# A change to a kernel

A Trainium2 kernel in raw Bass. Each change is traced through the code before it is run; then its result is given, and at the end why.

## The inputs

From the reference program:

~~~python
kernel_name = 'mk_conv_seq_d2_conv_nchw64_fa0c7b'
~~~

The reference program's inputs, by name, type and shape:

~~~text
x: float32 [8, 64, 256, 256]
L0_conv_qkv_w: float32 [64, 192]
L0_conv_qkv_b: float32 [192]
L0_conv_proj_w: float32 [64, 64]
L0_conv_proj_b: float32 [64]
L0_conv_rpb_table: float32 [225, 4]
L0_conv_norm1_g: float32 [64]
L0_conv_norm1_b: float32 [64]
L0_conv_norm2_g: float32 [64]
L0_conv_norm2_b: float32 [64]
L0_conv_ffn_w1: float32 [64, 256]
L0_conv_ffn_b1: float32 [256]
L0_conv_ffn_w2: float32 [256, 64]
L0_conv_ffn_w2_b: float32 [64]
L0_conv_dw_w: float32 [64, 1, 3, 3]
L0_conv_dw_b: float32 [64]
L1_conv_conv_w: float32 [72, 64]
L1_conv_bn_gamma: float32 [72]
L1_conv_bn_beta: float32 [72]
L1_conv_bn_mean: float32 [72]
L1_conv_bn_var: float32 [72]
L1_conv_lamb_l: float32 [64]
L1_conv_lamb_h: float32 [64]
L1_conv_inside_all: float32 [64, 1, 1]
~~~

## The kernel

This version passes the check below. Parts that the changes do not touch are left out, as marked.

~~~python
from contextlib import ExitStack
import concourse.bass as bass
from concourse import mybir
F32 = mybir.dt.float32
BF16 = mybir.dt.bfloat16
F16 = mybir.dt.float16
ALU = mybir.AluOpType
ACT = mybir.ActivationFunctionType
AX = mybir.AxisListType
C = 64
WS = 8
NH = 4
HD = C // NH
HID = 256
IMG = 256
B = 8
PAIRS = B // 2
TILES = IMG // WS
TOK = WS * IMG
NW = IMG // WS
BANK = 512
NCH = TOK // BANK
ROUNDS = NW // 2
LN_EPS = 1e-5
BN_EPS = 1e-5
G = 8
K2 = 9
YROWS = 10 + IMG
Y0 = 9
HC = HID // 128
FLUSH_STEPS = 3 + 2 + 7 + 2 + 2 + 3 + 3
TAPS = [t for t in range(K2) if t != K2 // 2]
PE_TAPS = TAPS[:4]
DVE_TAPS = TAPS[4:]
HALF = WS // 2
CONV_STEPS = 8 + 1 + 8
def halves():
    return ((0, slice(0, 64)), (1, slice(64, 128)))
def bass_window_block(nc, a, out):
    with ExitStack() as ctx:
        def sb(name, shape, dt=F32):
            return ctx.enter_context(nc.sbuf_tensor(name, shape, dt))
        def sem(name):
            return ctx.enter_context(nc.semaphore(name))
        ident = sb("ident", [128, 128])
        ident_bf = sb("ident_bf", [128, 128], BF16)
        centre = sb("centre", [128, 128])
        mean_of = sb("mean_of", [128, 2])
        headmask = sb("headmask", [128, NH])
        gsel = sb("gsel", [G * K2, C])
        kmask = sb("kmask", [G * K2, K2])
        mean_all = sb("mean_all", [128, 128])
        pick_row = sb("pick_row", [96, 16, 128], BF16)
        pick_max = sb("pick_max", [128, NCH, 2, 8, 128], BF16)
        w_u = sb("w_u", [128, NH, 128])
        b_u = sb("b_u", [128, NH])
        w_v = sb("w_v", [128, C])
        w_p = sb("w_p", [128, 2, 2, 128])
        b_p = sb("b_p", [128, 1])
        w_1 = sb("w_1", [128, HID])
        b_1 = sb("b_1", [128, HC])
        w_2 = sb("w_2", [128, HC, C])
        b_y = sb("b_y", [128, 1])
        taps0 = sb("taps0", [128, K2])
        bias_t = sb("bias_t", [128, NH, 64])
        bias_s = sb("bias_s", [128, NH, 64], F16)
        twice = sb("twice", [128, 128], F16)
# ... lines 68 to 80 left out
        lf_k = sb("lf_k", [G * K2, 2, K2])
        taps1 = sb("taps1", [128, K2])
        l1c = sb("l1c", [128, 8])
        const1 = sb("const1", [128, 1])
        half_neg = sb("half_neg", [128, 32])
        x_in = sb("x_in", [128, TOK])
        xb = sb("xb", [128, TOK])
        sq = sb("sq", [128, TOK])
        z1 = sb("z1", [128, NW, 64])
        z_bd = sb("z_bd", [128, NW, 128])
        u = sb("u", [128, NW, NH, 64])
        v = sb("v", [128, NW, 2, 2, 33])
        var = sb("var", [128, 32])
        rstd = sb("rstd", [128, 32])
        rstd3 = sb("rstd3", [128, 96], BF16)
        rstd_t = sb("rstd_t", [96, 128], BF16)
        zero32 = sb("zero32", [128, 32])
        mx = sb("mx", [128, 128], BF16)
        mx_t = sb("mx_t", [128, 128], BF16)
        rsum = sb("rsum", [128, 2, 8])
        o_n = sb("o_n", [128, 2, 128])
        o_t = sb("o_t", [128, 4, 128])
        x1 = sb("x1", [128, WS + 2, IMG + 2])
        z2 = sb("z2", [128, TOK])
        hid = sb("hid", [128, 2, 4, BANK])
        prob = hid[:, 0, :, :]
        f = sb("f", [128, WS + 1, IMG])
        acc = sb("acc", [128, 2])
        tot = sb("tot", [128, 1])
        mean2 = sb("mean2", [128, 2])
        flags = sb("flags", [128, 2])
        y_in = sb("y_in", [128, WS + 2, IMG + 2])
        res = sb("res", [128, WS, IMG])
        y_end = u[:, :, :, :].rearrange("p a b c -> p (a b c)")[:, 0:2 * 10 * 258].rearrange(
            "p (n r w) -> p n r w", n=2, r=10)
        res_end = hid[:, :, :, :].rearrange("p n j t -> p n (j t)").rearrange("p n (r w) -> p n r w", w=IMG)
        diag = sq[:, 0:len(PE_TAPS) * 128].rearrange("p (m c) -> p m c", c=128)
        ps = ctx.enter_context(nc.psum_tensor("ps", [128, 8, BANK], F32))
        stat_bank, proj_bank, s_bank, o_bank, t_bank = 2, 3, 4, 6, 7
        m_bank = stat_bank
        u_banks = (7, 3)
        f_banks = (2, 3, 6, 7)
        y_dram = nc.dram_tensor("y_scratch", [B, C, YROWS, IMG], F32, kind="Internal").ap()
        names = """const_loaded prep_mm prep_ev dve_chain dve_prep bn_root bn_var flush_chain pool_prep ready z_init
            x_loaded ln_mm ln_read squared stats var_ready rstd_ready pool_step rstd_tp rstd_copied
            zbd_ready u_mm u_ready guard_mm guard_max v_mm v_ready max_tp max_copied
            score_mm exp_done pv_mm o_recip o_ready o_tp o_copied proj_mm xb_ready x1_ready f1_mm gelu_done f2_mm
            f_ready conv_step f_shift f_centre y_done y_stored tot_step flush_step flush_done lf_mm lf_act lf_dve
            phase2_ready row_fix y_loaded edge_done tap_first tap_step res_done out_stored
            e_diag e_loaded0 e_loaded1 e_edge0 e_edge1 e_first0 e_first1 e_step0 e_step1 e_mm0 e_mm1
            e_read0 e_read1 e_done0 e_done1 e_stored0 e_stored1""".split()
        S = {n: sem(n) for n in names}
        xv = a["x"].rearrange("b c (i h) w -> b i c (h w)", h=WS)
        ctx.enter_context(nc.allow_non_contiguous_dma(reason="small weights"))
        block = ctx.enter_context(nc.Block())
        QB, PB, G1, B1N, G2, B2N, FB, DB, VB, KB = range(10)
        n_const = [0]
        @block.sync
        def _(sp):
            def ld(dst, src):
                sp.dma_start(dst, src).then_inc(S["const_loaded"], 16)
                n_const[0] += 16
            ld(ident[:], a["c_ident"])
            ld(centre[:], a["c_centre"])
            ld(mean_of[:], a["c_mean"])
            ld(headmask[:], a["c_head"])
            ld(gsel[:], a["c_gsel"])
            ld(kmask[:], a["c_kmask"])
            qkv_b = a["qkv_b"].rearrange("(k c o) -> k c o", k=3, o=1)
            def column(name):
                return a[name].rearrange("(c o) -> c o", o=1)
            for s, h in halves():
                ld(raw_w[h, :], a["qkv_w"])
                ld(raw_p[h, :], a["proj_w"])
                ld(raw_1[h, :], a["ffn_w1"])
                for k, src in ((QB, qkv_b[0]), (KB, qkv_b[1]), (VB, qkv_b[2]), (PB, column("proj_b")),
                               (G1, column("norm1_g")), (B1N, column("norm1_b")), (G2, column("norm2_g")),
                               (B2N, column("norm2_b")), (FB, column("ffn_w2_b")), (DB, column("dw_b"))):
                    ld(cols[h, k:k + 1], src)
                ld(taps0[h, :], a["dw_w"].rearrange("c o i j -> c (o i j)"))
                ld(l1c[h, 0:1], column("lamb_l"))
                ld(l1c[h, 1:2], column("lamb_h"))
                ld(l1c[h, 2:3], a["inside_all"].rearrange("c a b -> c (a b)"))
                ld(conv_w_t[h, :], a["conv_w"].rearrange("g c -> c g"))
            ld(b_1[:], a["ffn_b1"].rearrange("(k p) -> p k", k=HC))
            ld(w_2[:], a["ffn_w2"].rearrange("(k p) c -> p k c", k=HC))
            for k, name in enumerate(("bn_gamma", "bn_beta", "bn_mean", "bn_var")):
                ld(bn[:, k:k + 1], column(name))
            tab = a["rpb_t"]
            for m in range(64):
                r0, c0 = WS - 1 - m // WS, WS - 1 - m % WS
                for s in range(2):
                    src = tab.rearrange("h (r c) -> h r c", c=2 * WS - 1)[:, r0:r0 + WS, c0:c0 + WS]
                    ld(bias_t[64 * s + m:64 * s + m + 1, :, :].rearrange("p h (r c) -> p h r c", c=WS),
                       src.rearrange("(o h) r c -> o h r c", o=1))
            sp.wait_ge(S["z_init"], 1)
            for w in range(2):
                for h2 in range(2):
                    for s in range(2):
                        for hp in range(2):
                            p0 = 64 * w + 32 * hp + 16 * s
                            ld(w_p[p0:p0 + 16, w, h2, 64 * s:64 * s + 64],
                               a["proj_w"][HD * (2 * hp + h2):HD * (2 * hp + h2 + 1), :])
            def load_x(p, i):
                for s, h in halves():
                    sp.dma_start(x_in[h, :], xv[p + PAIRS * s, i, :, :]).then_inc(S["x_loaded"], 16)
            def fix_rows(p):
                sp.wait_ge(S["y_stored"], (p + 1) * 32 * (TILES + 2))
                for s in range(2):
                    yb = y_dram[p + PAIRS * s, :, :, :]
                    sp.dma_start(yb[:, Y0 - 1, :], yb[:, Y0 + 1, :]).then_inc(S["row_fix"], 16)
                    sp.dma_start(yb[:, Y0 + IMG, :], yb[:, Y0 + IMG - 2, :]).then_inc(S["row_fix"], 16)
                sp.wait_ge(S["row_fix"], (p + 1) * 64)
            def load_y(p, i, dst, signal):
                for s, h in halves():
                    sp.dma_start(dst[h, :, 1:257], y_dram[p + PAIRS * s, :, bass.ds(i * WS + Y0 - 1, WS + 2), :]
                                 ).then_inc(S[signal], 16)
            def store_res(p, i, src, signal):
                for s, h in halves():
                    sp.dma_start(out[p + PAIRS * s, :, bass.ds(i * WS, WS), :], src[h, :, :]).then_inc(S[signal], 16)
            def x_after(T, p, i):
                sp.wait_ge(S["xb_ready"], T + 2)
                sp.wait_ge(S["ln_read"], 16 * T + 12)
                load_x(p, i)
            def out_tile(N, p, i, more):
                sp.wait_ge(S["res_done"], N + 1)
                store_res(p, i, res, "out_stored")
                sp.wait_ge(S["out_stored"], 32 * N + 32)
                if more:
                    load_y(p, i + 1, y_in, "y_loaded")
            load_x(0, 0)
            sp.wait_ge(S["xb_ready"], 1)
            sp.wait_ge(S["ln_read"], 4)
            load_x(0, 1)
            with sp.Fori(0, TILES - 2) as i:
                x_after(i, 0, i + 2)
            x_after(TILES - 2, 1, 0)
            x_after(TILES - 1, 1, 1)
            fix_rows(0)
            load_y(0, 0, y_in, "y_loaded")
            with sp.Fori(1, PAIRS - 1) as p:
                with sp.Fori(0, TILES - 2) as i:
                    x_after(p * TILES + i, p, i + 2)
                    out_tile((p - 1) * TILES + i, p - 1, i, True)
# ... lines 225 to 237 left out
            fix_rows(P3)
            sp.wait_ge(S["phase2_ready"], PAIRS)
            for n in range(2):
                load_y(P3, n, y_end[:, n, :, :], f"e_loaded{n}")
            with sp.Fori(0, TILES // 2 - 1) as j:
                for n in range(2):
                    sp.wait_ge(S[f"e_done{n}"], j + 1)
                    store_res(P3, 2 * j + n, res_end[:, n, :, :], f"e_stored{n}")
                    load_y(P3, 2 * j + 2 + n, y_end[:, n, :, :], f"e_loaded{n}")
            for n in range(2):
                sp.wait_ge(S[f"e_done{n}"], TILES // 2)
                store_res(P3, TILES - 2 + n, res_end[:, n, :, :], f"e_stored{n}")
            for n in range(2):
                sp.wait_ge(S[f"e_stored{n}"], 32 * (TILES // 2))
            sp.wait_ge(S["out_stored"], 32 * TILES * P3)
        @block.gpsimd
        def _(pool):
            add, sub = ALU.add, ALU.subtract
            nc.gpsimd.memset(half_neg[:], -0.5).then_inc(S["pool_prep"], 1)
            nc.gpsimd.memset(zero32[:], 0.0).then_inc(S["pool_prep"], 1)
            pool.wait_ge(S["pool_prep"], 2)
            pool.wait_ge(S["bn_var"], 1)
            nc.gpsimd.tensor_tensor(bn[:, 7:8], bn[:, 6:7], half_neg[0:G * K2, 0:1], ALU.pow).then_inc(S["bn_root"], 1)
            pool.wait_ge(S["ready"], 1)
            def root(n):
                tt = nc.gpsimd.tensor_tensor
                pool.wait_ge(S["var_ready"], n)
                tt(rstd[:], var[:], half_neg[:], ALU.pow).then_inc(S["pool_step"], 1)
                pool.wait_ge(S["pool_step"], 5 * n - 4)
                tt(rstd3[:, 0:32], rstd[:], zero32[:], add).then_inc(S["pool_step"], 1)
                pool.wait_ge(S["pool_step"], 5 * n - 3)
                tt(rstd[:], rstd[:], rstd3[:, 0:32], sub).then_inc(S["pool_step"], 1)
                pool.wait_ge(S["pool_step"], 5 * n - 2)
                tt(rstd3[:, 32:64], rstd[:], zero32[:], add).then_inc(S["pool_step"], 1)
                pool.wait_ge(S["pool_step"], 5 * n - 1)
                tt(rstd[:], rstd[:], rstd3[:, 32:64], sub).then_inc(S["pool_step"], 1)
                pool.wait_ge(S["pool_step"], 5 * n)
                tt(rstd3[:, 64:96], rstd[:], zero32[:], add).then_inc(S["rstd_ready"], 1)
            def residual_input(t):
                pool.wait_ge(S["x_loaded"], 32 * t + 32)
                nc.gpsimd.tensor_tensor(xb[:], x_in[:], b_p[:, 0:1].broadcast_to([128, TOK]),
                                        ALU.add).then_inc(S["xb_ready"], 1)
            residual_input(0)
            root(1)
            with pool.Fori(0, PAIRS) as p:
                with pool.Fori(0, TILES) as i:
                    T = p * TILES + i
                    root(2 * T + 2)
                    pool.wait_ge(S["x1_ready"], 4 * T + 4)
                    residual_input(T + 1)
                    root(2 * T + 3)
        @block.tensor
        def _(pe):
            mm = nc.tensor.matmul
            pe.wait_ge(S["dve_prep"], 1)
            M = ps[:, 7, :]
            for s, h in halves():
                mm(ps[h, 0, 0:64], gain_w[h, 0:64], centre[h, 64 * s:64 * s + 64], start=True, stop=True)
                mm(ps[h, 0, 64:128], gain_w[h, 64:128], centre[h, 64 * s:64 * s + 64], start=True, stop=True)
                mm(ps[h, 0, 128:192], centre[h, 64 * s:64 * s + 64], gain_w[h, 128:192], start=True, stop=True)
                mm(ps[h, 1, 0:HID], centre[h, 64 * s:64 * s + 64], gain_1[h, :], start=True, stop=True)
                for k in range(3):
                    mm(ps[h, 2, k:k + 1], raw_w[h, 64 * k:64 * k + 64], cols[h, B1N:B1N + 1], start=True, stop=True)
            for k in range(HC):
                mm(ps[:, 3, k:k + 1], raw_1[0:64, 128 * k:128 * k + 128], cols[0:64, B2N:B2N + 1],
                   start=True, stop=True)
            for hp in range(2):
                last = nc.tensor.transpose(ps[:, 4, 64 * hp:64 * hp + 64],
                                           bias_t[0:64, 2 * hp:2 * hp + 2, :].rearrange("p h n -> p (h n)"),
                                           ident[0:64, 0:64])
            last.then_inc(S["prep_mm"], 1)
            pe.wait_ge(S["prep_ev"], 1)
            for s, h in halves():
                for hh in range(NH):
                    mm(ps[h, 0, 64 * hh:64 * hh + 64], q_masked[h, hh, :], qk_t[h, 64:128], start=True, stop=True)
                    mm(ps[h, 1, hh:hh + 1], qk_t[h, 64:128], vecs[h, 4 + hh:5 + hh], start=True, stop=True)
                last = mm(ps[h, 2, 0:1], raw_p[h, :], vecs[h, 2:3], start=True, stop=True)
            last.then_inc(S["prep_mm"], 1)
            pe.wait_ge(S["ready"], 1)
            def hi(ap):
                return ap.bitcast(BF16)[:, 1::2]
            def norm_mean(base, n, rhs, first=False):
                if n >= 2 or not first:
                    pe.wait_ge(S["ln_read"], base + n - 1)
                mm(ps[:, n % 2, :], mean_all[:], rhs, start=True, stop=True).then_inc(S["ln_mm"], 1)
            def norm_stats(n, c):
                pe.wait_ge(S["squared"], 4 * n - 3 + c)
                for k in range(4 * c, 4 * c + 4):
                    last = mm(ps[:, stat_bank, 2 * k:2 * k + 2], sq[:, 128 * k:128 * k + 128], mean_of[:],
                              start=True, stop=True)
                if c == NCH - 1:
                    last.then_inc(S["stats"], 1)
            def norm_turn(n):
                pe.wait_ge(S["rstd_ready"], n)
                nc.tensor.transpose(ps[0:96, stat_bank, 64:128].bitcast(BF16), rstd3[:],
                                    ident_bf[:]).then_inc(S["rstd_tp"], 1)
            def norm_spread(base, n, ln, k, first=False):
                pe.wait_ge(S["rstd_copied"], ln)
                if n >= 2 or not first:
                    pe.wait_ge(S["ln_read"], base + n - 1)
                bank = n % 2
                for j in range(4):
                    last = mm(ps[:, bank, 128 * j:128 * j + 128], pick_row[:, 4 * k + j, :], rstd_t[:],
                              start=True, stop=True)
                last.then_inc(S["ln_mm"], 1)
            x_windows = x_in[:].rearrange("p (r w c) -> p w r c", r=WS, c=WS)
            z1_flat = z1[:].rearrange("p w t -> p (w t)")
            def x_chunk(k):
                return x_windows[:, 8 * k:8 * k + 8, :, :]
            def x1_chunk(k):
                return x1[:, 2 + 2 * k:4 + 2 * k, 1:257]
            def project_u(g, k, hh):
                n = 4 * k + hh
                if n >= 4:
                    pe.wait_ge(S["u_ready"], 16 * g + n - 1)
                mm(ps[:, u_banks[n % 2] if n >= 2 else s_bank + n, :], w_u[:, hh, :], z1_flat[:, BANK * k:BANK * k + BANK],
                   start=True, stop=True).then_inc(S["u_mm"], 1)
                if k:
                    guard(g, k - 1, hh)
            def project_v(g, k):
                pe.wait_ge(S["zbd_ready"], 4 * g + k + 1)
                if k:
                    pe.wait_ge(S["v_ready"], 4 * g + k)
                for w8 in range(8):
                    last = mm(ps[:, o_bank, 64 * w8:64 * w8 + 64], z_bd[:, 8 * k + w8, :], w_v[:],
                              start=True, stop=True)
                last.then_inc(S["v_mm"], 1)
            def guard(g, k, j):
                n = 4 * k + j
                hp, w4 = j // 2, j % 2
                pe.wait_ge(S["u_ready"], 16 * g + 4 * k + 2 * hp + 2)
                if n >= 2:
                    pe.wait_ge(S["guard_max"], 16 * g + n - 1)
                bank = s_bank + n % 2
                mm(ps[:, bank, :], ident_bf[:], bias_g[:, hp:hp + 1, :].broadcast_to([128, 8, 64]),
                   start=True, stop=False, skip_group_check=True)
                for q in range(4):
                    w = 8 * k + 4 * w4 + q
                    last = mm(ps[:, bank, 128 * q:128 * q + 128],
                              hi(u[:, w, 2 * hp:2 * hp + 2, :].rearrange("p a n -> p (a n)")),
                              hi(z_bd[:, w, :]), start=False, stop=(q == 3), skip_group_check=True)
                last.then_inc(S["guard_mm"], 1)
            def max_turn(g):
                pe.wait_ge(S["guard_max"], 16 * g + 16)
                nc.tensor.transpose(ps[:, s_bank, 0:64].bitcast(BF16), mx[:], ident_bf[:]).then_inc(S["max_tp"], 1)
            def rounds(T):
                def scores(r):
                    bank = s_bank + r % 2
                    if r >= 2:
                        pe.wait_ge(S["exp_done"], 16 * T + r - 1)
                    mm(ps[:, bank, :], twice[:], bias_s[:].rearrange("p h n -> p (h n)").unsqueeze(1).broadcast_to(
                        [128, 2, 256]), start=True, stop=False, skip_group_check=True)
                    for w2 in range(2):
                        w = 2 * r + w2
                        for hp in range(2):
                            mm(ps[:, bank, 256 * w2 + 128 * hp:256 * w2 + 128 * hp + 128],
                               pick_max[:, w // 8, hp, w % 8, :], mx_t[:], start=False, stop=False,
                               skip_group_check=True)
                        last = mm(ps[:, bank, 256 * w2:256 * w2 + 256], z_bd[:, w, :],
                                  u[:, w, :, :].rearrange("p h n -> p (h n)"), start=False,
                                  stop=True, skip_group_check=True)
                    last.then_inc(S["score_mm"], 1)
                def values(r):
                    pe.wait_ge(S["exp_done"], 16 * T + r + 1)
                    if r:
                        pe.wait_ge(S["o_ready"], 32 * T + 2 * r)
                    for w2 in range(2):
                        for hp in range(2):
                            c = 66 * (2 * w2 + hp)
                            last = mm(ps[:, o_bank, c:c + 66],
                                      prob[:, r % 4, 256 * w2 + 128 * hp:256 * w2 + 128 * hp + 128],
                                      v[:, 2 * r + w2, hp, :, :].rearrange("p s d -> p (s d)"), start=True, stop=True)
                    last.then_inc(S["pv_mm"], 1)
                def turn(r):
                    pe.wait_ge(S["o_ready"], 32 * T + 2 * r + 2)
                    if r % 4 == 0 and r:
                        pe.wait_ge(S["o_copied"], 4 * T + r // 4)
                    nc.tensor.transpose(ps[:, t_bank, 128 * (r % 4):128 * (r % 4) + 128], o_n[:, r % 2, :],
                                        ident[:]).then_inc(S["o_tp"], 1)
                def project(q):
                    pe.wait_ge(S["o_copied"], 4 * T + q + 1)
                    if q:
                        pe.wait_ge(S["x1_ready"], 4 * T + q)
                    for w2 in range(2):
                        for h2 in range(2):
                            last = mm(ps[:, proj_bank, 256 * w2:256 * w2 + 256], w_p[:, w2, h2, :],
                                      o_t[:, :, 64 * h2:64 * h2 + 64], start=(h2 == 0), stop=(h2 == 1))
                    last.then_inc(S["proj_mm"], 1)
                PROJECT_AT = (7, 11, 15, ROUNDS + 2)
                for r in range(ROUNDS + 3):
# ... lines 428 to 454 left out
            def up(T, k):
                pe.wait_ge(S["ln_read"], 16 * T + 21 + k)
                for hc in range(HC):
                    for s, h in halves():
                        j = 2 * hc + s
                        if k:
                            pe.wait_ge(S["gelu_done"], 16 * T + 4 * (k - 1) + j + 1)
                        mm(ps[:, f_banks[j], :], w_1[h, 128 * hc:128 * hc + 128], z2[h, BANK * k:BANK * k + BANK],
                           start=True, stop=True).then_inc(S["f1_mm"], 1)
            def down(T, k):
                if k >= 2:
                    pe.wait_ge(S["f_ready"], 4 * T + k + 1)
                for s, h in halves():
                    for hc in range(HC):
                        j = 2 * hc + s
                        pe.wait_ge(S["gelu_done"], 16 * T + 4 * k + j + 1)
                        last = mm(ps[h, s_bank + k % 2, :], w_2[:, hc, :], hid[:, k % 2, j, :],
                                  start=(hc == 0), stop=(hc == HC - 1))
                last.then_inc(S["f2_mm"], 1)
            pe.wait_ge(S["x_loaded"], 32)
            for k in range(4):
# ... lines 476 to 488 left out
            with pe.Fori(0, PAIRS) as p:
                with pe.Fori(0, TILES) as i:
                    T = p * TILES + i
                    g = T + 1
                    X = 8 + 16 * T
# ... lines 494 to 545 left out
                pe.wait_ge(S["flush_done"], p + 1)
                mm(ps[0:G * K2, m_bank, 0:2], conv_w_t[:], mean2[:], start=True, stop=True).then_inc(S["lf_mm"], 1)
                pe.wait_ge(S["lf_dve"], 2 * p + 2)
                for s, h in halves():
                    last = mm(ps[h, m_bank, 64:64 + K2], gsel[:], lf_k[:, s, :], start=True, stop=True)
                last.then_inc(S["lf_mm"], 1)
                pe.wait_ge(S["phase2_ready"], p + 1)
            def second_taps(j, n, first):
                pe.wait_ge(S[f"e_edge{n}"], j + 1)
                if not first:
                    pe.wait_ge(S[f"e_done{n}"], j)
                for k in range(NCH):
                    for m, t in enumerate(PE_TAPS):
                        last = mm(ps[:, 4 * n + k, :], diag[:, m, :],
                                  y_end[:, n, t // 3 + 2 * k:t // 3 + 2 * k + 2, t % 3:t % 3 + IMG],
                                  start=(m == 0), stop=(m == len(PE_TAPS) - 1))
                    last.then_inc(S[f"e_mm{n}"], 1)
            pe.wait_ge(S["e_diag"], len(PE_TAPS))
            for n in range(2):
                second_taps(0, n, True)
# ... lines 566 to 569 left out
        def _(act):
            actf = nc.scalar.activation
            def store_y(p, i, rows, r0=0):
                for s, h in halves():
                    act.dma_start(y_dram[p + PAIRS * s, :, bass.ds(i * WS, rows), :],
                                  f[h, r0:r0 + rows, :]).then_inc(S["y_stored"], 16)
            act.wait_ge(S["ready"], 1)
            def square(k, d, read):
                act.wait_ge(S["ln_read"], read)
                actf(sq[:, BANK * k:BANK * k + BANK], d[:, BANK * k:BANK * k + BANK], ACT.Square).then_inc(
                    S["squared"], 1)
            def copy_rstd(n):
                act.wait_ge(S["rstd_tp"], n)
                actf(rstd_t[:], ps[0:96, stat_bank, 64:128].bitcast(BF16), ACT.Copy).then_inc(S["rstd_copied"], 1)
            z1_flat = z1[:].rearrange("p w t -> p (w t)")
            def diagonal(k, read):
                act.wait_ge(S["ln_read"], read)
                for s, h in halves():
                    last = actf(z_bd[h, 8 * k:8 * k + 8, 64 * s:64 * s + 64], z1[h, 8 * k:8 * k + 8, :], ACT.Copy)
                last.then_inc(S["zbd_ready"], 1)
            def take_uv(g, k, read, beside=None, early=None):
                for hh in range(NH):
# ... lines 592 to 603 left out
                for s, h in halves():
                    last = actf(v[h, 8 * k:8 * k + 8, :, s, 0:32],
                                ps[h, o_bank, :].rearrange("p (w a d) -> p w a d", w=8, a=2), ACT.Copy)
                last.then_inc(S["v_ready"], 1)
            def copy_max(g):
                act.wait_ge(S["max_tp"], g + 1)
                actf(mx_t[:], ps[:, s_bank, 0:64].bitcast(BF16), ACT.Copy).then_inc(S["max_copied"], 1)
            for k in range(4):
                square(k, z1_flat, k + 1)
# ... lines 613 to 616 left out
            def body(T, p, i, second):
                g = T + 1
                def copy_o(q):
                    act.wait_ge(S["o_tp"], 16 * T + 4 * q + 4)
                    if q:
                        act.wait_ge(S["proj_mm"], 4 * T + q)
                    actf(o_t[:, :, :].rearrange("p a b -> p (a b)"), ps[:, t_bank, :],
                         ACT.Copy).then_inc(S["o_copied"], 1)
                for r in range(ROUNDS):
                    if r == ROUNDS - 1:
                        copy_rstd(2 * T + 2)
                    act.wait_ge(S["score_mm"], 16 * T + r + 1)
                    if r >= 4:
                        act.wait_ge(S["pv_mm"], 16 * T + r - 3)
                    actf(prob[:, r % 4, :], ps[:, s_bank + r % 2, :], ACT.Exp).then_inc(S["exp_done"], 1)
                    if r >= 6 and (r - 6) % 4 == 0:
                        copy_o((r - 6) // 4)
# ... lines 634 to 641 left out
                    if second and r == 11:
                        act.wait_ge(S["y_loaded"], 32 * (T - TILES) + 32)
                        actf(res[:], y_in[:, 1:9, 1:257], ACT.Identity, bias=const1[:, 0:1],
                             scale=taps1[:, 4:5]).then_inc(S["tap_first"], 1)
                    if r == 14:
                        act.wait_ge(S["y_done"], T + 1)
                        store_y(p, i, WS)
                def beside(k, hh):
                    if (k, hh) == (0, 1):
                        act.wait_ge(S["y_stored"], 32 * (T + 2 * p + 1))
                        actf(f[:, 0, :], f[:, WS, :], ACT.Copy).then_inc(S["f_shift"], 1)
                    if (k, hh) == (0, 3):
                        act.wait_ge(S["x1_ready"], 4 * T + 4)
                        actf(f[:, 1:5, :], x1[:, 2:6, 1:257], ACT.Copy, scale=taps0[:, 4:5]).then_inc(
                            S["f_centre"], 1)
                    if (k, hh) == (1, 3):
                        act.wait_ge(S["f_shift"], T + 1)
                        actf(f[:, 5:9, :], x1[:, 6:10, 1:257], ACT.Copy, scale=taps0[:, 4:5]).then_inc(
                            S["f_centre"], 1)
                    if (k, hh) in ((1, 1), (1, 2), (2, 0), (2, 1)):
                        c = 2 * (k - 1) + hh - (k == 1)
                        square(c, z2, 16 * T + (15, 16, 18, 19)[c])
                for k in range(NCH):
                    take_uv(g, k, 16 * T + (13, 14, 17, 20)[k], beside, (lambda: copy_o(3)) if k == 0 else None)
                copy_rstd(2 * T + 3)
                for k in range(NCH):
                    for j in range(4):
                        act.wait_ge(S["f1_mm"], 16 * T + 4 * k + j + 1)
                        if k >= 2 and j == 0:
                            act.wait_ge(S["f2_mm"], 4 * T + k - 1)
                        actf(hid[:, k % 2, j, :], ps[:, f_banks[j], :], ACT.Gelu,
                             bias=b_1[:, j // 2:j // 2 + 1]).then_inc(S["gelu_done"], 1)
                    if k == 0:
                        copy_max(g)
            def flush(p):
                act.wait_ge(S["flush_step"], 2 * p + 1)
                actf(f[:, 0, :], f[:, 0, :], ACT.Identity, bias=b_y[:, 0:1], accum_out=acc[:, 0:1])
                actf(f[:, 1:WS, :], f[:, 1:WS, :], ACT.Identity, bias=b_y[:, 0:1],
                     accum_out=acc[:, 1:2]).then_inc(S["lf_act"], 1)
                act.wait_ge(S["lf_act"], 3 * p + 1)
                store_y(p, TILES, WS)
                act.wait_ge(S["flush_step"], 2 * p + 2)
                actf(f[:, WS, :], f[:, WS, :], ACT.Identity, bias=b_y[:, 0:1],
                     accum_out=acc[:, 0:1]).then_inc(S["lf_act"], 1)
                act.wait_ge(S["lf_act"], 3 * p + 2)
                store_y(p, TILES + 1, 1, WS)
                act.wait_ge(S["lf_dve"], 2 * p + 1)
                actf(lf[:], lf[:], ACT.Tanh).then_inc(S["lf_act"], 1)
            with act.Fori(0, TILES) as i:
                body(i, 0, i, False)
            flush(0)
            with act.Fori(1, PAIRS) as p:
                with act.Fori(0, TILES) as i:
                    body(p * TILES + i, p, i, True)
                flush(p)
            act.wait_ge(S["phase2_ready"], PAIRS)
            def second_first(j, n, first):
                y = y_end[:, n, :, :]
                act.wait_ge(S[f"e_loaded{n}"], 32 * j + 32)
                actf(y[:, :, 0:1], y[:, :, 2:3], ACT.Copy)
                actf(y[:, :, 257:258], y[:, :, 255:256], ACT.Copy).then_inc(S[f"e_edge{n}"], 1)
                if not first:
                    act.wait_ge(S[f"e_stored{n}"], 32 * j)
                actf(res_end[:, n, :, :], y[:, 1:9, 1:257], ACT.Identity, bias=const1[:, 0:1],
                     scale=taps1[:, 4:5]).then_inc(S[f"e_first{n}"], 1)
            for n in range(2):
                second_first(0, n, True)
            with act.Fori(1, TILES // 2) as j:
                for n in range(2):
                    second_first(j, n, False)
        @block.vector
        def _(dve):
            V = nc.vector
            step = [0]
            def chain(ins):
                step[0] += 1
                ins.then_inc(S["dve_chain"], 1)
                dve.wait_ge(S["dve_chain"], step[0])
            chain(V.memset(w_p[:].rearrange("p a b c -> p (a b c)"), 0.0))
            V.memset(w_u[:].rearrange("p a b -> p (a b)"), 0.0).then_inc(S["z_init"], 1)
            chain(V.memset(x1[:].rearrange("p a b -> p (a b)"), 0.0))
            chain(V.memset(v[:].rearrange("p w a s d -> p (w a s d)"), 0.0))
            for s, h in halves():
                chain(V.memset(v[h, :, :, s, 32:33], 1.0))
            chain(V.memset(z_bd[:].rearrange("p w t -> p (w t)"), 0.0))
            chain(V.memset(f[:].rearrange("p a b -> p (a b)"), 0.0))
            dve.wait_ge(S["const_loaded"], n_const[0])
            chain(V.tensor_copy(ident_bf[:], ident[:]))
            for j in range(3):
                chain(V.tensor_copy(pick_row[32 * j:32 * j + 32, :, :].rearrange("r k (s c) -> r (k s) c", s=2),
                                    ident[32 * j:32 * j + 32, 32 * j:32 * j + 32].unsqueeze(2).broadcast_to([32, 32, 64])))
            chain(V.tensor_scalar(mean_all[:].rearrange("p (s c) -> p s c", s=2),
                                  mean_of[:].unsqueeze(2).broadcast_to([128, 2, 64]), 1.0, None, ALU.mult))
            for s, h in halves():
                chain(V.tensor_scalar(twice[h, :].rearrange("p (a m) -> p a m", a=2),
                                      ident[h, 64 * s:64 * s + 64].unsqueeze(1).broadcast_to([64, 2, 64]),
# ... lines 738 to 745 left out
            rest = sq[:, 0:256].rearrange("p (h n) -> p h n", h=NH)
            chain(V.tensor_copy(bias_s[:], bias_t[:]))
            chain(V.tensor_tensor(rest, bias_t[:], bias_s[:], ALU.subtract))
            chain(V.tensor_scalar(bias_s[64:128, :, :], rest[64:128, :, :], 2.0 ** 11, None, ALU.mult))
            chain(V.tensor_scalar(gain_w[:], raw_w[:], cols[:, G1:G1 + 1], None, ALU.mult))
# ... lines 751 to 773 left out
            chain(V.scalar_tensor_tensor(l1c[:, 5:6], l1c[:, 2:3], -1.0, l1c[:, 0:1], ALU.mult, ALU.mult))
            V.tensor_scalar(bn[:, 6:7], bn[:, 3:4], BN_EPS, None, ALU.add).then_inc(S["bn_var"], 1)
            V.memset(tot[:], 0.0).then_inc(S["f_ready"], 2)
            chain(V.memset(flags[:], 0.0))
# ... lines 778 to 782 left out
            def d1(n, k):
                dve.wait_ge(S["ln_mm"], n)
                xp = x_in[:].rearrange("p (r w c) -> p w r c", r=WS, c=WS)[:, 8 * k:8 * k + 8, :, :]
                V.tensor_tensor(z1[:, 8 * k:8 * k + 8, :].rearrange("p w (r c) -> p w r c", c=WS), xp,
                                ps[:, k % 2, :].rearrange("p (w r c) -> p w r c", w=8, c=WS),
                                ALU.subtract).then_inc(S["ln_read"], 1)
            def variance(n):
                dve.wait_ge(S["stats"], n)
                V.tensor_scalar(var[:], ps[:, stat_bank, 0:32], LN_EPS, None, ALU.add).then_inc(S["var_ready"], 1)
            def apply1(n, bank, k):
                dve.wait_ge(S["ln_mm"], n)
                zk = z1[:, 8 * k:8 * k + 8, :].rearrange("p w t -> p (w t)")
                V.tensor_tensor(zk, zk, ps[:, bank, :], ALU.mult).then_inc(S["ln_read"], 1)
            def row_max(g, k, j):
                n = 4 * k + j
                dve.wait_ge(S["guard_mm"], 16 * g + n + 1)
                V.tensor_reduce(mx[:, 8 * n:8 * n + 8], ps[:, s_bank + n % 2, :].rearrange("p (w m) -> p w m", w=8),
                                AX.X, ALU.max).then_inc(S["guard_max"], 1)
            def residual(T, q):
                dve.wait_ge(S["proj_mm"], 4 * T + q + 1)
                dve.wait_ge(S["xb_ready"], T + 1)
                for w2 in range(2):
                    w0 = 8 * q + w2
                    last = V.tensor_tensor(
                        x1[:, 2:10, 1:257].rearrange("p r (w c) -> p w r c", c=WS)[:, w0:w0 + 7:2, :, :],
                        ps[:, proj_bank, 256 * w2:256 * w2 + 256].rearrange("p (w r c) -> p w r c", w=4, r=WS),
                        xb[:].rearrange("p (r w c) -> p w r c", r=WS, c=WS)[:, w0:w0 + 7:2, :, :],
                        ALU.add)
                last.then_inc(S["x1_ready"], 1)
            def conv_tap(n, rows, src, dst, wait):
                t = TAPS[n]
                return V.scalar_tensor_tensor(dst, src[:, t // 3:t // 3 + rows, t % 3:t % 3 + IMG],
                                              wait[:, t:t + 1], dst, ALU.mult, ALU.add)
            dve.wait_ge(S["x_loaded"], 32)
            for k in range(4):
# ... lines 818 to 826 left out
            def body(T, second):
                g = T + 1
                X = 8 + 16 * T
                N = T - TILES
                def d2(n, k):
                    dve.wait_ge(S["ln_mm"], X + n + 1)
                    V.tensor_tensor(z2[:, BANK * k:BANK * k + BANK].rearrange("p (r w) -> p r w", r=2),
                                    x1[:, 2 + 2 * k:4 + 2 * k, 1:257],
                                    ps[:, n % 2, :].rearrange("p (r w) -> p r w", r=2),
                                    ALU.subtract).then_inc(S["ln_read"], 1)
                def apply2(n, k):
                    dve.wait_ge(S["ln_mm"], X + n + 1)
                    zk = z2[:, BANK * k:BANK * k + BANK]
                    V.tensor_tensor(zk, zk, ps[:, n % 2, :], ALU.mult).then_inc(S["ln_read"], 1)
                def conv_half(m, before, known=False):
                    if not known:
                        dve.wait_ge(S["conv_step"], before - 1)
                    r0 = HALF * (m % 2)
                    conv_tap(m // 2, HALF, x1[:, r0:r0 + HALF + 2, :], f[:, r0:r0 + HALF, :], taps0).then_inc(
                        S["conv_step"], 1)
                def second_half(m):
                    if m == 0:
                        dve.wait_ge(S["tap_first"], N + 1)
                        dve.wait_ge(S["edge_done"], N + 1)
                    elif m > 1:
                        dve.wait_ge(S["tap_step"], 15 * N + m - (m < 15))
                    r0 = HALF * (m % 2)
                    conv_tap(m // 2, HALF, y_in[:, r0:r0 + HALF + 2, :], res[:, r0:r0 + HALF, :], taps1).then_inc(
                        S["tap_step" if m < 15 else "res_done"], 1)
                for r in range(ROUNDS):
# ... lines 857 to 861 left out
                    O = ps[:, o_bank, 0:264].rearrange("p (g d) -> p g d", d=33)
# ... lines 863 to 925 left out
                dve.wait_ge(S["y_done"], T + 1)
                V.scalar_tensor_tensor(tot[:], acc[:, 0:1], flags[:, 0:1], tot[:], ALU.mult, ALU.add).then_inc(
                    S["tot_step"], 1)
                dve.wait_ge(S["tot_step"], 4 * T + 1)
                V.scalar_tensor_tensor(tot[:], acc[:, 1:2], flags[:, 1:2], tot[:], ALU.mult, ALU.add).then_inc(
                    S["tot_step"], 1)
                V.tensor_copy(flags[:, 0:1], flags[:, 1:2]).then_inc(S["tot_step"], 1)
# ... lines 933 to 936 left out
                def second_halves():
                    nonlocal m2
                    for _ in range(beside.pop(0)):
                        second_half(m2)
                        m2 += 1
# ... lines 942 to 949 left out
                for k in range(NCH):
                    dve.wait_ge(S["f2_mm"], 4 * T + k + 1)
                    fk = f[:, 1 + 2 * k:3 + 2 * k, :]
                    V.tensor_tensor(fk, fk, ps[:, s_bank + k % 2, :].rearrange("p (r w) -> p r w", r=2),
                                    ALU.add).then_inc(S["f_ready"], 1)
                    if k < 3:
                        second_halves()
                dve.wait_ge(S["f_ready"], 4 * T + 6)
            def finish(p):
                n_fl = [0]
                def flush(ins):
                    n_fl[0] += 1
                    ins.then_inc(S["flush_chain"], 1)
                    dve.wait_ge(S["flush_chain"], FLUSH_STEPS * p + n_fl[0])
# ... lines 964 to 981 left out
                V.tensor_scalar(lf[:], ps[0:G * K2, m_bank, 0:2], bn[:, 4:5], bn[:, 5:6], ALU.mult,
                                ALU.add).then_inc(S["lf_dve"], 1)
                dve.wait_ge(S["lf_act"], 3 * p + 3)
                V.tensor_scalar(lf_k[:, 0, :], kmask[:], lf[:, 0:1], None, ALU.mult)
# ... lines 986 to 1003 left out
            for m, t in enumerate(PE_TAPS):
                V.tensor_scalar(diag[:, m, :], ident[:], taps1[:, t:t + 1], None, ALU.mult).then_inc(S["e_diag"], 1)
            with dve.Fori(0, TILES // 2) as j:
                for n in range(2):
                    y, r, nt = y_end[:, n, :, :], res_end[:, n, :, :], len(DVE_TAPS)
                    dve.wait_ge(S[f"e_edge{n}"], j + 1)
                    dve.wait_ge(S[f"e_first{n}"], j + 1)
                    for m, t in enumerate(DVE_TAPS):
                        V.scalar_tensor_tensor(r, y[:, t // 3:t // 3 + WS, t % 3:t % 3 + IMG], taps1[:, t:t + 1], r,
                                               ALU.mult, ALU.add).then_inc(S[f"e_step{n}"], 1)
                        dve.wait_ge(S[f"e_step{n}"], nt * j + m + 1)
                    for k in range(NCH):
# ... lines 1016 to 1019 left out
                        V.tensor_tensor(rk, rk, ps[:, 4 * n + k, :].rearrange("p (r w) -> p r w", r=2),
                                        ALU.add).then_inc(S[f"e_read{n}" if k < NCH - 1 else f"e_done{n}"], 1)
_INS = ["qkv_w", "proj_w", "ffn_w1", "ffn_w2", "qkv_b", "proj_b", "norm1_g", "norm1_b", "norm2_g", "norm2_b",
        "ffn_b1", "ffn_w2_b", "dw_w", "dw_b"]
# ... lines 1024 to 1038 left out
def kernel(**inputs):
# ... lines 1040 to 1052 left out
    aps = {n[3:]: nc.dram_tensor(n, v.shape, _mybir.dt.from_np(v.dtype), kind="ExternalInput").ap()
           for n, v in arrays.items()}
    out = nc.dram_tensor("out_0", arrays["in_x"].shape, _mybir.dt.float32, kind="ExternalOutput").ap()
# ... lines 1056 to 1059 left out
~~~

## The check

Each version is built for the chip and then run in the instruction-level simulator with its race detector on. The run must end, and the outputs must be finite and agree with the reference within bounds. A version can fail by a data race, a semaphore race, a deadlock, NaN or inf, wrong values, a read of memory that it has not written, or a refusal by the build. The simulator fills memory that was never written with NaN and refuses most reads of bytes that still belong to an earlier tile.

## Change 1, to the kernel above

~~~diff
--- before.py
+++ after.py
@@ -30,7 +30,8 @@
 HC = HID // 128
 FLUSH_STEPS = 3 + 2 + 7 + 2 + 2 + 3 + 3
 TAPS = [t for t in range(K2) if t != K2 // 2]
-PE_TAPS = TAPS[:4]
+PE_TAPS = TAPS[:3]
+ACT_TAP = TAPS[3]
 DVE_TAPS = TAPS[4:]
 HALF = WS // 2
 CONV_STEPS = 8 + 1 + 8
@@ -114,6 +115,7 @@
         y_end = u[:, :, :, :].rearrange("p a b c -> p (a b c)")[:, 0:2 * 10 * 258].rearrange(
             "p (n r w) -> p n r w", n=2, r=10)
         res_end = hid[:, :, :, :].rearrange("p n j t -> p n (j t)").rearrange("p n (r w) -> p n r w", w=IMG)
+        tap_end = (z2[:].rearrange("p (r w) -> p r w", w=IMG), xb[:].rearrange("p (r w) -> p r w", w=IMG))
         diag = sq[:, 0:len(PE_TAPS) * 128].rearrange("p (m c) -> p m c", c=128)
         ps = ctx.enter_context(nc.psum_tensor("ps", [128, 8, BANK], F32))
         stat_bank, proj_bank, s_bank, o_bank, t_bank = 2, 3, 4, 6, 7
@@ -127,7 +129,7 @@
             score_mm exp_done pv_mm o_recip o_ready o_tp o_copied proj_mm xb_ready x1_ready f1_mm gelu_done f2_mm
             f_ready conv_step f_shift f_centre y_done y_stored tot_step flush_step flush_done lf_mm lf_act lf_dve
             phase2_ready row_fix y_loaded edge_done tap_first tap_step res_done out_stored
-            e_diag e_loaded0 e_loaded1 e_edge0 e_edge1 e_first0 e_first1 e_step0 e_step1 e_mm0 e_mm1
+            e_diag e_tap0 e_tap1 e_loaded0 e_loaded1 e_edge0 e_edge1 e_first0 e_first1 e_step0 e_step1 e_mm0 e_mm1
             e_read0 e_read1 e_done0 e_done1 e_stored0 e_stored1""".split()
         S = {n: sem(n) for n in names}
         xv = a["x"].rearrange("b c (i h) w -> b i c (h w)", h=WS)
@@ -169,10 +171,11 @@
             tab = a["rpb_t"]
             for m in range(64):
                 r0, c0 = WS - 1 - m // WS, WS - 1 - m % WS
-                for s in range(2):
-                    src = tab.rearrange("h (r c) -> h r c", c=2 * WS - 1)[:, r0:r0 + WS, c0:c0 + WS]
-                    ld(bias_t[64 * s + m:64 * s + m + 1, :, :].rearrange("p h (r c) -> p h r c", c=WS),
-                       src.rearrange("(o h) r c -> o h r c", o=1))
+                src = tab.rearrange("h (r c) -> h r c", c=2 * WS - 1)[:, r0:r0 + WS, c0:c0 + WS]
+                ld(bias_t[m:m + 1, :, :].rearrange("p h (r c) -> p h r c", c=WS),
+                   src.rearrange("(o h) r c -> o h r c", o=1))
+            sp.wait_ge(S["const_loaded"], n_const[0])
+            ld(bias_t[64:128, :, :], bias_t[0:64, :, :])
             sp.wait_ge(S["z_init"], 1)
             for w in range(2):
                 for h2 in range(2):
@@ -286,6 +289,11 @@
                     pool.wait_ge(S["x1_ready"], 4 * T + 4)
                     residual_input(T + 1)
                     root(2 * T + 3)
+            with pool.Fori(0, TILES // 2) as j:
+                for n in range(2):
+                    pool.wait_ge(S[f"e_tap{n}"], j + 1)
+                    nc.gpsimd.tensor_tensor(res_end[:, n, :, :], res_end[:, n, :, :], tap_end[n],
+                                            add).then_inc(S[f"e_first{n}"], 1)
         @block.tensor
         def _(pe):
             mm = nc.tensor.matmul
@@ -358,9 +366,11 @@
                 pe.wait_ge(S["zbd_ready"], 4 * g + k + 1)
                 if k:
                     pe.wait_ge(S["v_ready"], 4 * g + k)
-                for w8 in range(8):
-                    last = mm(ps[:, o_bank, 64 * w8:64 * w8 + 64], z_bd[:, 8 * k + w8, :], w_v[:],
-                              start=True, stop=True)
+                mm(ps[:, o_bank, 0:64], z_bd[:, 8 * k, :], w_v[:], start=True, stop=True)
+                for w8 in range(1, 8):
+                    for s, h in halves():
+                        last = mm(ps[h, o_bank, 64 * w8:64 * w8 + 64], z1[h, 8 * k + w8, :], w_v[h, :],
+                                  start=True, stop=True)
                 last.then_inc(S["v_mm"], 1)
             def guard(g, k, j):
                 n = 4 * k + j
@@ -703,7 +713,10 @@
                 if not first:
                     act.wait_ge(S[f"e_stored{n}"], 32 * j)
                 actf(res_end[:, n, :, :], y[:, 1:9, 1:257], ACT.Identity, bias=const1[:, 0:1],
-                     scale=taps1[:, 4:5]).then_inc(S[f"e_first{n}"], 1)
+                     scale=taps1[:, 4:5])
+                t = ACT_TAP
+                actf(tap_end[n], y[:, t // 3:t // 3 + WS, t % 3:t % 3 + IMG], ACT.Copy,
+                     scale=taps1[:, t:t + 1]).then_inc(S[f"e_tap{n}"], 1)
             for n in range(2):
                 second_first(0, n, True)
             with act.Fori(1, TILES // 2) as j:
~~~

### Trace

1. The diff, hunk by hunk.
 - `PE_TAPS = TAPS[:3]`, `ACT_TAP = TAPS[3]`: TAPS is [0,1,2,3,5,6,7,8], so PE holds 0,1,2, ACT holds 3, DVE holds 5..8.
 - `tap_end`: [128, 8, 256] views of `z2` (n=0) and `xb` (n=1).
 - Semaphores `e_tap0`, `e_tap1` added.
 - `bias_t`: 64 DMAs into partitions 0..63, a wait, then one SBUF-to-SBUF copy to 64..127.
 - Pool: a final loop that adds `tap_end[n]` into `res_end[:, n]` and increments `e_first{n}`.
 - PE `project_v`: slot 0 stays a full matmul from `z_bd`; slots 1..7 become two 64-row matmuls from `z1`, bank 6.
 - ACT `second_first`: the `res_end` write loses its increment; a new ACT write of `tap_end[n]` increments `e_tap{n}`.

2. Tap coverage. The centre is applied by ACT with `taps1[:, 4:5]`; 3 + 1 + 4 other taps make 8. `diag` shrinks to `sq[:, 0:384]`, and both the `e_diag` wait and its producer loop use `len(PE_TAPS)`, giving 3 on each side. In `second_taps`, `stop=(m == len(PE_TAPS) - 1)` falls on m=2. Arithmetic is complete.

3. The `bias_t` load. Could the mid wait pass early? `sp.wait_ge(S["const_loaded"], n_const[0])` uses the count of everything issued so far on that semaphore, so it is met only when all of it has landed. The Trainium skill's DMA engine page makes the full completion count the ordering for a DMA that reads what an earlier one wrote, and this is that wait. The copy goes through `ld`, so it adds 16, and DVE's `dve.wait_ge(S["const_loaded"], n_const[0])` is traced after the sync block, hence covers it. Both halves formerly received the same table slice, so values match. `z_init` comes from DVE memsets that precede DVE's wait; no cycle arises.

4. `project_v`. Is the product unchanged? `diagonal` writes `z_bd[h, w, 64*s:64*s+64]` from `z1[h, w, :]`, and the rest of `z_bd` is zero from the memset. Output rows of half s are therefore `z1[h].T @ w_v[h]`, which is what the pairs of matmuls form. Each half lands on `ps[h, o_bank, ...]`, 64 partitions, column tile at 0 or 64 and row tile at 0 or 64: different quadrants, so the row-tile hazard within one bank and quadrant is not met. Each matmul has `start=True, stop=True` and nothing accumulates, so cleared bits do no harm. The preparation code already writes `ps[h, 0, ...]` from `[h]` operands in the same way.
 Is `z1` ready? `zbd_ready` follows ACT's read of `z1`, which followed `ln_read`. Is it overwritten early? `project_u` already reads `z1`, and the next `d1` waits `ln_mm` of a later PE matmul; matmuls complete in program order. That closes.

5. Pool's loop. `add` is bound at the top of that block. Operands are SBUF only, fp32, [128, 8, 256] each, legal for GpSimd. For j=0, n=0: wait `e_tap0` ≥ 1, add, `e_first0` = 1; DVE's `e_first0` ≥ 1 then passes. For j=31: wait 32, produce 32. ACT makes 1 + 31 increments per n, so counts agree. No cycle: ACT at j needs `e_stored{n}` ≥ 32*j, which needs DVE at j-1, which needs Pool at j-1.

6. `tap_end` reuse. At trip j ACT rewrites `tap_end[n]` after `e_stored{n}` ≥ 32*j; that follows `e_done{n}`, which follows DVE's wait on `e_first{n}`, which follows Pool's read at j-1. Ordered.
 For the first trip, `z2` was last read by PE in `up`, and ACT waited every `f1_mm`. `xb` was last read by DVE `residual(127)`, before `phase2_ready`. Pool's last `residual_input(128)` writes `xb` before `root(257)`; Pool's last `rstd_ready` is followed by the PE transpose and ACT's `copy_rstd`. Each Q7 core runs its queue in order, so that completion stands behind the `xb` write. The sync lines feeding tile 128 are left out; nothing rests on them.

7. The `res_end` write without an increment. ACT writes `res_end`, then the tap, and only the tap increments. Pool waits on the tap. ScalarE is a strict FIFO, and `flush` similarly signals only the second of two activations, so the signal stands for both. Another engine is covered by this.

8. What does the new activation itself read? `y[:, t // 3:t // 3 + WS, t % 3:t % 3 + IMG]` with t=3 is rows 1..8, columns 0..255. Column 0 is not loaded from DRAM: `load_y` fills `dst[h, :, 1:257]`. Column 0 is written by ACT itself, `actf(y[:, :, 0:1], y[:, :, 2:3], ACT.Copy)`, at the head of the same `second_first`. Before the change, the only later ACT read was `y[:, 1:9, 1:257]`, which touches neither edge column; edge columns were read only by PE and DVE, both behind `wait_ge(S[f"e_edge{n}"], j + 1)`.

9. Does any ACT wait order that read after the write? Between them, on ACT at j=0, n=0: edge copy of column 0, edge copy of column 257 (`e_edge0` = 1), the `res_end` activation, then the tap. With `first=True` there is no wait at all. At j=1 the one wait is `e_stored0` ≥ 32, which concerns trip 0's store and does not follow from trip 1's edge copies. No `act.wait_ge(S[f"e_edge{n}"], ...)` exists in the printed function. So it is a same-engine read-after-write with no semaphore, on 8 elements per partition.

10. Does in-order issue on ACT settle it? The Trainium skill's Vector engine page reports that a same-engine read-after-write is not made safe by the queue: it needs a semaphore, and a ScalarE accumulator result used as the next operation's scale was read stale. It also notes one intervening operation removed the effect there on silicon, for DVE; two stand between here, one of them 2048 elements long, so values would probably be right. The detector, however, judges ordering. The kernel's own habits show what it asks: in `beside`, ACT waits `act.wait_ge(S["f_shift"], T + 1)`, an increment by ACT itself several activations earlier, before rewriting `f[:, 8]` that the shift copy read; DVE waits on its own `e_step{n}` at every tap, Pool on its own `pool_step`. A distance of a few instructions did not excuse those hazards, so step 7's argument (a later signal for another engine's wait) does not cover a read on ACT without any wait.

11. Weighing. The `bias_t` copy, split `project_v`, Pool loop and buffer reuse all close. The one open place is ACT's tap-3 read of column 0 against ACT's own edge copy, present on every schedule at j=0, n=0. The forecast is a report of a data race on `y_end` (the `u` buffer); the residual doubt is whether the detector excuses in-order accesses on ScalarE.

Verdict before the run: it fails with a data race (chance of passing: 14 in 100).

### Result

The version failed with a data race.

~~~text
RaceCondition: Single-core race (core 0)
READ(u) without proper synchronization with prior op WRITE(u) which is Activation instruction #11175, but this READ is only synchronized with Activation instructions through #11174.
Prior Instruction I-2810 : ACT Activation wait:S[e_loaded0]>=32 out=[dt.float32@u_set:[[8192, 128], [258, 10]]] in=[dt.float32@u_set+2:[[8192, 128], [258, 10]], 0, 1, 0] func=ActivationFunctionType.Copy 
Current Instruction I-2813 : ACT Activation out=[dt.float32@z2_set:[[2048, 128], [1, 2048]]] in=[dt.float32@u_set+258:[[8192, 128], [258, 8], [1, 256]], 0, dt.float32@taps1_set+3:[[9, 128], [1, 1]], 0] func=ActivationFunctionType.Copy  update:S[e_tap0]++1
~~~

## Trying a fix

Steps 8 to 10 found it: I-2810 is ACT's write of column 0, I-2813 the tap-3 read from u_set+258; the write is #11175, ACT's sync reaches #11174. The repair needs an ACT wait on `e_edge{n}` before that read, covering both buffers and every trip.

~~~diff
--- before.py
+++ after.py
@@ -716,4 +716,5 @@
                      scale=taps1[:, 4:5])
                 t = ACT_TAP
+                act.wait_ge(S[f"e_edge{n}"], j + 1)
                 actf(tap_end[n], y[:, t // 3:t // 3 + WS, t % 3:t % 3 + IMG], ACT.Copy,
                      scale=taps1[:, t:t + 1]).then_inc(S[f"e_tap{n}"], 1)
~~~

Each call adds one to `e_edge{n}` with its second edge copy, so `j + 1` is met only after both copies of that trip, as PE and DVE already rely on. The increment stands earlier in ACT's own queue, so no cycle arises and no count changes. The remaining risk is a fault behind the first: the reuse of `xb` through `rstd_ready`, or Pool's final loop. Both orders appear to close, so a pass is likely. Chance of passing: 87 in 100.

The patched version passed the check.

The run confirms the cause: with one wait on `e_edge{n}` the version passes, though it was not run on a chip. The wait cures the fault by ordering the tap read behind the edge writes. It also covers column 257, which tap 3 does not read. No part of the change is lost, and no other hunk was tested alone.

## Why change 1 failed

The rule, from the message: a read on the same engine (ScalarE here) still needs a wait or an explicit drain that covers the earlier write. Before the change, ACT's later read was `y[:, 1:9, 1:257]`, clear of both edge columns.

Chip harm is unclear: the Trainium skill's Vector engine page measures stale same-engine reads without a semaphore but says one intervening DVE operation removes them; here two activations intervene.

The trace in hindsight. The forecast of the trace was right, and steps 8 and 9 decided it. Step 11's doubt, whether the checker excuses in-order accesses on ScalarE, is settled by the message: it does not. Step 5 miscounts: `TILES // 2` is 16, so the last trip is j=15, with wait 16 and produce 16, and ACT makes 1 + 15 increments per n; its conclusion that the counts agree still holds.

To carry over. When an instruction is added to an engine's queue, compare its full read window, edge columns included, with what that same engine wrote earlier, and look for a semaphore wait or an explicit drain between the two that covers the write.
